# A change to a kernel

A Trainium2 kernel in raw Bass. Each change is traced through the code before it is run; then its result is given, and at the end why.

## The inputs

From the reference program:

~~~python
kernel_name = 'mk_conv_seq_d4_conv_nhwc512_r4_fe2bd6'
~~~

The reference program's inputs, by name, type and shape:

~~~text
x: float32 [8, 16, 16, 128]
L0_conv_Wq: float32 [128, 16]
L0_conv_bq: float32 [16]
L0_conv_Wk: float32 [128, 16]
L0_conv_bk: float32 [16]
L0_conv_Wv: float32 [128, 128]
L0_conv_bv: float32 [128]
L0_conv_gamma: float32 [1]
L1_conv_w1: float32 [2, 8, 16, 16]
L1_conv_b1: float32 [2, 8, 16]
L1_conv_w2: float32 [2, 8, 16, 16]
L1_conv_b2: float32 [2, 8, 16]
L2_conv_Wq: float32 [128, 16]
L2_conv_bq: float32 [16]
L2_conv_Wk: float32 [128, 16]
L2_conv_bk: float32 [16]
L2_conv_Wv: float32 [128, 128]
L2_conv_bv: float32 [128]
L2_conv_gamma: float32 [1]
L3_conv_gn_gamma: float32 [128]
L3_conv_gn_beta: float32 [128]
L3_conv_wq: float32 [128, 128]
L3_conv_bq: float32 [128]
L3_conv_wk: float32 [128, 128]
L3_conv_bk: float32 [128]
L3_conv_wv: float32 [128, 128]
L3_conv_bv: float32 [128]
L3_conv_wo: float32 [128, 128]
L3_conv_bo: float32 [128]
~~~

## The kernel

This version passes the check below. Parts that the changes do not touch are left out, as marked.

~~~python
from collections import namedtuple
from contextlib import ExitStack
import numpy as np
import concourse.bass as bass
from concourse import mybir
BATCH, HEIGHT, WIDTH, C = 8, 16, 16, 128
TOKENS = HEIGHT * WIDTH
TILE = 128
TILES = TOKENS // TILE
LAYERS = 4
MIXER, NORMED = 1, 3
CQ = C // 8
CV = C + 1
BLOCKS, BS = 8, 16
GROUPS = 32
SHRINK = 0.01
WARM_UP = 3
EPS = 1e-6
# ... lines 19 to 45 left out
def shape_constants():
# ... lines 47 to 62 left out
    half_average = np.kron(np.eye(GROUPS), np.full((size, size), 0.5 / size))
    return {
        "ident": eye, "cas": cas(np.outer(c, c), C), "forward": np.hstack(forward),
        "backward": np.hstack(backward), "mask": mask, "half_average": half_average,
    }
CONSTANTS = ["cas", "forward", "backward", "mask", "half_average"]
CONSTANT_WIDTHS = [C, FREQ, TILES * TILE, C, C]
# ... lines 70 to 76 stand in the diff
    return job is not None and job.layer != MIXER
def mixes(job):
    return job is not None and job.layer == MIXER
def scales(job):
    return attends(job) and job.layer > MIXER
def is_plain(job):
    return attends(job) and job.layer != NORMED
def by_age(now, plain, normed):
    if is_plain(job_at(now, plain)):
        return job_at(now, plain)
    last = job_at(now, normed)
    return last if last is not None and last.layer == NORMED else None
def plain_pair(job):
    return is_plain(job) and job.image % PAIR == 0
# ... lines 91 to 100 stand in the diff
    return job.image // PAIR
HC = C // 2
HC = C // 2
GROUP = 32
# ... lines 105 to 116 stand in the diff
    ALU = mybir.AluOpType
    ACT = mybir.ActivationFunctionType
    ctx = ExitStack()
    with ctx:
        def sb(name, shape):
            return ctx.enter_context(nc.sbuf_tensor(name, shape, fp32))
        def sem(name):
            return ctx.enter_context(nc.semaphore(name))
        ident_columns = sb("ident_columns", [C, C + len(COLUMNS)])
        ident = ident_columns[:, 0:C]
        column = {n: ident_columns[:, C + k:C + k + 1] for k, n in enumerate(COLUMNS)}
        constants = sb("constants", [C, sum(CONSTANT_WIDTHS)])
        at, views = 0, {}
# ... lines 130 to 134 left out
        values = sb("values", [C, 3 * C])
        blocks = sb("blocks", [C, 2, 3, BS])
        layer3 = sb("layer3", [C, 4 * C + 1])
# ... lines 138 to 148 left out
        y_bias = sb("y_bias", [C, 2])
# ... lines 150 to 154 left out
        stream = sb("stream", [C, BATCH, TOKENS])
# ... lines 156 to 161 left out
        probs = sb("probs", [TILE, 2, TILES, TOKENS])
        total = sb("total", [TILE, 2, TILES])
        inverse = sb("inverse", [TILE, 4, TILES])
        probs_t = sb("probs_t", [TILE, 2, TILES, TOKENS])
# ... lines 166 to 169 left out
        y_top = sb("y_top", [C, 2, TOKENS])
# ... lines 171 to 186 left out
        banks = ctx.enter_context(nc.psum_tensor("banks", [128, 8, 512], fp32))
        def half(job):
            return job.image % 2
# ... lines 190 to 195 left out
        def energy_pair(job, tile):
            at, column_at = QUARTER_BANKS[2 * tile], half(job) * TILE
            return banks[:, at:at + 2, column_at:column_at + TILE]
        u_bank, z_bank = banks[:, 2, 0:TOKENS], banks[:, 2, 0:FREQ]
# ... lines 200 to 211 stand in the diff
        values_loaded = sem("values_loaded")
        blocks_loaded = sem("blocks_loaded")
        constants_loaded = sem("constants_loaded")
        layer3_loaded = sem("layer3_loaded")
# ... lines 216 to 223 stand in the diff
        halves_made = sem("halves_made")
        diagonal_ready = sem("diagonal_ready")
        mixer_ready = sem("mixer_ready")
        pool_constants = sem("pool_constants")
        u_psum, u_ready = sem("u_psum"), sem("u_ready")
        v_psum, v_ready = sem("v_psum"), sem("v_ready")
        energy_psum, negated_ready = sem("energy_psum"), sem("negated_ready")
        probs_ready, inverse_ready = sem("probs_ready"), sem("inverse_ready")
        scaled_ready = sem("scaled_ready")
        probs_t_psum, probs_t_ready = sem("probs_t_psum"), sem("probs_t_ready")
        mixed_psum = sem("mixed_psum")
        layer_done = {n: sem(f"layer_done{n}") for n in range(LAYERS)}
# ... lines 236 to 239 left out
        y_psum, y_top_ready, y_ready = sem("y_psum"), sem("y_top_ready"), sem("y_ready")
        g_psum, g_ready = sem("g_psum"), sem("g_ready")
        back_psum, turned_ready = sem("back_psum"), sem("turned_ready")
        stats_ready, mean_sum_ready = sem("stats_ready"), sem("mean_sum_ready")
        group_mean_psum, group_mean_ready = sem("group_mean_psum"), sem("group_mean_ready")
        spread_steps, spread_ready = sem("spread_steps"), sem("spread_ready")
        variance_psum, group_var_ready = sem("variance_psum"), sem("group_var_ready")
# ... lines 247 to 263 left out
        def flat(t):
            return t.rearrange("p t k -> p (t k)")
# ... lines 266 to 272 left out
        def load_x(engine, k):
            begin, end = X_LOADS[k]
            at = TILES * C
            engine.dma_start(rows[:, begin:end].rearrange("p b t c -> p (b t c)"),
                             x_rows_d[:, begin * at:end * at]).then_inc(x_loaded[k], 16)
        def store(engine, i, at, tokens):
            engine.dma_start(out[:, i, at:at + tokens],
                             stream[:, i, at:at + tokens]).then_inc(stored, 16)
        @block.sync
        def _(sp):
            sp.dma_start(plain[:, :, :, :], plain_d).then_inc(plain_loaded, 16)
            for k in range(len(XT_LOADS)):
                load_xt(sp, k)
            sp.dma_start(blocks[:, :, :, :], blocks_d).then_inc(blocks_loaded, 16)
            sp.dma_start(constants[:, :], constants_d).then_inc(constants_loaded, 16)
# ... lines 288 to 294 stand in the diff
        def _(pool):
            def attention_rows():
# ... lines 297 to 366 left out
            def activate_other(job):
# ... lines 368 to 371 left out
                for side in range(2):
                    own = slice(side * HC, (side + 1) * HC)
# ... lines 374 to 377 left out
            def normalize(job):
                i = job.image
                pool.wait_ge(scale_steps, (i // PAIR + 1) * 4)
                if i >= 4:
                    pool.wait_ge(energy_psum, nth(job) - 4)
                pool.tensor_scalar(normed[:, i % 4, :], stream[:, i, :], gn_scale[:, i:i + 1],
                                   gn_shift[:, i:i + 1], ALU.mult, ALU.add).then_inc(
                                       normed_ready, 1)
            def slot(now):
# ... lines 387 to 399 stand in the diff
            pool.memset(minus_half[:, :], -0.5).then_inc(pool_constants, 1)
# ... lines 401 to 407 stand in the diff
            def small_products(b, wq_t, bk_wk_t, bq, bq_rows):
                bk, wk_t = bk_wk_t[:, 0:1], bk_wk_t[:, 1:C + 1]
# ... lines 410 to 417 stand in the diff
                if name == "weights3":
                    pe.wait_ge(layer3_loaded, 16)
                    pe.wait_ge(ident_loaded, 16)
                    pe.wait_ge(rows3_ready, 2)
                    mm = small_products(b, layer3[:, 0:C], layer3[:, C:2 * C + 1], column["bq3"],
                                        bq3_rows[:, :])
                elif name == "values3":
                    mm = nc.tensor.matmul(b[:, 0:C], wv_t, wo, start=True, stop=True)
                elif name == "bias3":
                    mm = nc.tensor.matmul(b[:, 0:C], bv3_rows[:, :], wo, start=True, stop=True)
                elif name == "mixer0":
                    pe.wait_ge(diagonal_ready, 7)
                    mm = nc.tensor.matmul(b[:, 0:C], cas, diagonal[:, 0, 0], start=True, stop=True)
                elif name == "mixer1":
                    mm = nc.tensor.matmul(b[:, 0:C], cas, diagonal[:, 1, 0], start=True, stop=True)
                elif name == "mixer2":
                    mm = nc.tensor.matmul(b[:, 0:C], a2_t, i_plus_b[:, :], start=True, stop=True)
                else:
                    nc.tensor.matmul(b[:, 0:C], b2_t, i_plus_b[:, :], start=True, stop=False)
# ... lines 437 to 451 stand in the diff
                    pe.wait_ge(u_ready, nth(job) - 1)
                for i in range(PAIR):
                    wait_channels_first(pe, Job(job.layer, job.image + i))
                    source = channels_first(Job(job.layer, job.image + i))
                    for which in range(2):
                        for group in range(GROUPED):
                            tile = group % TILES if which else group // TILES
                            at = group * GROUP
                            mm = nc.tensor.matmul(
                                qk_bank[at:at + GROUP, which, i],
                                plain[:, job.layer // 2, which],
                                source[:, tile * TILE:(tile + 1) * TILE], start=True, stop=True)
# ... lines 464 to 469 stand in the diff
                    mm = nc.tensor.matmul(value_bank[:, tile * CV:(tile + 1) * CV],
                                          channels_first(job)[:, tile * TILE:(tile + 1) * TILE],
                                          vw[NORMED][:, :], start=True, stop=True)
                mm.then_inc(v_psum, 1)
            def values_of_pair(job):
                if job.image == 0:
                    pe.wait_ge(weights_ready[job.layer], 2)
                if job == Job(MIXER + 1, 0):
# ... lines 478 to 483 stand in the diff
                        mm = nc.tensor.matmul(plain_value_bank[:, i, tile],
                                              source[:, tile * TILE:(tile + 1) * TILE],
                                              vw[job.layer][:, 0:C], start=True, stop=True)
                mm.then_inc(v_psum, PAIR)
            def energies(job):
                pe.wait_ge(u_ready, nth(job))
                if job.image == 0:
                    pe.wait_ge(negated_ready, (nth(job) - 1) * TILES)
                for tile in range(TILES):
                    mm = nc.tensor.matmul(
                        energy_bank(job)[:, tile * TOKENS:(tile + 1) * TOKENS],
                        u[:, half(job), tile, :], channels_first(job), start=True, stop=True)
                mm.then_inc(energy_psum, 1)
            def energies_of_pair(job):
# ... lines 498 to 503 stand in the diff
                for i in range(PAIR):
                    for group in range(GROUPED):
                        own = slice(group * GROUP, group * GROUP + CQ)
                        mm = nc.tensor.matmul(
# ... lines 508 to 524 stand in the diff
                    pe.wait_ge(ready, before + tile + 1)
                    for m in range(TILES):
                        at = m * TOKENS + tile * TILE
                        mm = nc.tensor.transpose(
                            probs_t_bank[:, at:at + TILE],
                            probs[:, half(job), tile, m * TILE:(m + 1) * TILE], ident)
                mm.then_inc(probs_t_psum, 1)
            def mix_values(job):
                pe.wait_ge(probs_t_ready, nth(job))
                pe.wait_ge(v_ready, nth(job))
                n, i = job
                if i > 0:
                    pe.wait_ge(layer_done[n], i)
                elif n == NORMED:
                    pe.wait_ge(layer_done[n - 1], BATCH)
                elif n == MIXER + 1:
                    pe.wait_ge(layer_done[MIXER], BATCH)
                values_of = v[:, i]
                if n == 0:
                    for tile in range(TILES):
                        for m in range(TILES):
                            mm = nc.tensor.matmul(
                                mixed_bank[:, tile * C:(tile + 1) * C],
                                probs_t[:, half(job), m, tile * TILE:(tile + 1) * TILE],
                                values_of[:, m, 0:C], start=(m == 0), stop=(m == TILES - 1))
                else:
                    for m in range(TILES):
                        mm = nc.tensor.matmul(mixed_bank, values_of[:, m, 0:C],
# ... lines 553 to 564 stand in the diff
                    pairs = HALF[tile]
                    mm = nc.tensor.matmul(sums_and_differences[:, :, at:at + pairs],
                                          rows[:, i, tile, :],
                                          halves(views["forward"][:, 2 * at:2 * (at + pairs)]),
                                          start=True, stop=True)
                    at += pairs
                mm.then_inc(z_psum, 1)
# ... lines 572 to 584 left out
            def second_product(job):
                i = job.image
                pe.wait_ge(act_ready, (i + 1) * 2)
# ... lines 588 to 602 stand in the diff
                            start=True, stop=True)
                mm.then_inc(y_psum, 1)
            def backward_channels(job):
# ... lines 606 to 618 stand in the diff
            def turn(job):
                i = job.image
                if i >= BATCH - PAIR:
# ... lines 622 to 627 stand in the diff
                    at = TOKENS + tile * TILE
                    nc.tensor.transpose(result_bank(job)[:, at:at + TILE], rows[:, i, tile, :],
                                        ident)
            def backward_tokens(job):
                i = job.image
                pe.wait_ge(g_ready, i + 1)
                for tile in range(TILES):
                    mm = nc.tensor.matmul(result_bank(job)[:, tile * TILE:(tile + 1) * TILE],
                                          g[:, half(job), tile, :],
                                          views["backward"][:, tile * TILE:(tile + 1) * TILE],
                                          start=True, stop=True)
# ... lines 639 to 699 stand in the diff
                act.wait_ge(u_psum, nth(job))
                nc.scalar.activation(flat(u[:, half(job)]), u_bank, ACT.Identity,
                                     bias=uw[:, C:C + 1]).then_inc(u_ready, 1)
            def move_pair(job):
                act.wait_ge(u_psum, nth(job) + PAIR - 1)
# ... lines 705 to 719 left out
            def move_probs(job):
                act.wait_ge(probs_t_psum, nth(job))
                nc.scalar.activation(flat(probs_t[:, half(job)]), probs_t_bank,
                                     ACT.Copy).then_inc(probs_t_ready, 1)
            def move_z(job):
                act.wait_ge(z_psum, job.image + 1)
                nc.scalar.activation(z[:, half(job)], z_bank, ACT.Copy).then_inc(z_ready, 1)
            def move_of_sums(job):
                act.wait_ge(w_psum, job.image + 1)
                nc.scalar.activation(of_sums[:, half(job)], w_bank[:, 0:SUMS],
# ... lines 730 to 740 stand in the diff
                nc.scalar.activation(turned[:, half(job)], result_bank(job)[:, TOKENS:2 * TOKENS],
                                     ACT.Copy).then_inc(turned_ready, 1)
            def slot(now):
                this, back1, back2, back3 = (job_at(now, k) for k in range(4))
# ... lines 745 to 760 left out
                if mixes(back3):
                    move_turned(back3)
            act.dma_start(ident_columns[:, :], ident_columns_d).then_inc(ident_loaded, 16)
# ... lines 764 to 777 stand in the diff
            def attention_weights(b):
                nc.vector.tensor_scalar(uw[:, :], b[:, 1:C + 2], -SCALE3, None,
                                        ALU.mult).then_inc(weights_ready[3], 1)
                nc.vector.tensor_scalar(vw[3][:, C:CV], b[:, 0:1], SCALE3, None,
                                        ALU.mult).then_inc(weights_ready[3], 1)
                nc.vector.tensor_scalar(vb[3][:, C:CV], b[:, C + 2:C + 3], SCALE3, None,
                                        ALU.mult).then_inc(weights_ready[3], 1)
            def gated_values(n):
                loaded = values0 if n == 0 else values
                gamma = column["gamma0" if n == 0 else "gamma2"]
                dve.wait_ge(values0_loaded if n == 0 else values_loaded, 16)
                nc.vector.tensor_scalar(vw[n][:, 0:C], loaded[:, 0:C], gamma, None,
# ... lines 790 to 798 stand in the diff
                    nc.vector.tensor_copy(vw[3][:, 0:C], b[:, 0:C]).then_inc(weights_ready[3], 1)
                elif name == "bias3":
                    dve.wait_ge(values_loaded, 16)
                    nc.vector.tensor_tensor(vb[3][:, 0:C], b[:, 0:C], values[:, 2 * C:3 * C],
                                            ALU.add).then_inc(weights_ready[3], 1)
                else:
# ... lines 805 to 807 left out
                    else:
                        at = (k - 2) * HC
                        nc.vector.tensor_copy(second[at:at + HC, 0], b[0:HC, 0:HC])
                        nc.vector.tensor_copy(second[at:at + HC, 1], b[HC:C, HC:C]).then_inc(
                            mixer_ready, 1)
                if name == "mixer3":
                    for k, sign in ((0, -1.0), (1, 1.0)):
                        nc.vector.tensor_scalar(y_bias[:, k:k + 1], b[:, C:C + 1], column["b2n"],
                                                sign * SHRINK, ALU.add, ALU.add).then_inc(
                                                    mixer_ready, 1)
                made = {"weights3": (weights_ready[3], 3), "values3": (weights_ready[3], 4),
# ... lines 819 to 825 stand in the diff
                dve.wait_ge(v_psum, nth(job))
                nc.vector.tensor_tensor(
                    v[:, job.image], value_bank.rearrange("p (t k) -> p t k", t=TILES),
                    vb[NORMED][:, :].unsqueeze(1).to_broadcast([TILE, TILES, CV]),
                    ALU.add).then_inc(v_ready, 1)
# ... lines 831 to 840 left out
            def negate_energies(job):
                if job.layer == NORMED:
                    dve.wait_ge(v_ready, nth(job))
                dve.wait_ge(energy_psum, nth(job) + (PAIR - 1 if plain_pair(job) else 0))
                for tile in range(TILES):
                    if is_plain(job):
                        nc.vector.tensor_scalar(
                            negated[:, half(job), tile, :].rearrange("p (t k) -> p t k", t=TILES),
                            energy_pair(job, tile), -1.0, FMAX, ALU.mult, ALU.min,
                            accum_out=lowest[:, half(job), tile:tile + 1]).then_inc(
                                negated_ready, 1)
                        continue
                    nc.vector.tensor_scalar(
                        negated[:, half(job), tile, :],
                        energy_bank(job)[:, tile * TOKENS:(tile + 1) * TOKENS],
                        v[:, job.image, tile, C:CV], FMAX, ALU.subtract, ALU.min,
                        accum_out=lowest[:, half(job), tile:tile + 1]).then_inc(negated_ready, 1)
            def invert_total(job, tile):
                dve.wait_ge(probs_ready, (nth(job) - 1) * TILES + tile + 1)
                nc.vector.reciprocal(inverse[:, job.image % 4, tile:tile + 1],
                                     total[:, half(job), tile:tile + 1]).then_inc(
                                         inverse_ready, 1)
            def add_residual(job):
                n, i = job
                dve.wait_ge(mixed_psum, nth(job))
                if n == 0:
                    if i in (X_LOADS[0][0], X_LOADS[1][0]):
                        dve.wait_ge(x_loaded[0 if i == 0 else 1], 16)
                    dve.wait_ge(inverse_ready, nth(job) * TILES)
                    for tile in range(TILES):
                        add = nc.vector.scalar_tensor_tensor(
                            rows[:, i, tile, :], mixed_bank[:, tile * C:(tile + 1) * C],
                            inverse[:, i % 4, tile:tile + 1], rows[:, i, tile, :], ALU.mult,
                            ALU.add)
                else:
                    if n == NORMED:
                        dve.wait_ge(normed_ready, i + 1)
# ... lines 878 to 883 stand in the diff
                nc.vector.bn_stats(stats[:, i].rearrange("p e s -> p (e s)"),
                                   stream[:, i, :]).then_inc(stats_ready, 1)
            def sum_means(pair):
                this = slice(pair * PAIR, (pair + 1) * PAIR)
                dve.wait_ge(stats_ready, (pair + 1) * PAIR)
# ... lines 889 to 913 stand in the diff
                dve.wait_ge(of_sums_ready, i + 1)
                if i >= 2:
# ... lines 916 to 921 left out
            def activate(job):
# ... lines 923 to 926 left out
                for side in range(2):
                    own = slice(side * HC, (side + 1) * HC)
# ... lines 929 to 931 left out
            def add_turned(job):
                i = job.image
                dve.wait_ge(back_psum, i + 1)
                dve.wait_ge(turned_ready, i + 1)
                nc.vector.tensor_tensor(stream[:, i, :], result_bank(job)[:, 0:TOKENS],
                                        turned[:, half(job)],
                                        ALU.add).then_inc(layer_done[MIXER], 1)
            def slot(now):
# ... lines 940 to 946 stand in the diff
                if moved_pair is not None:
# ... lines 948 to 955 stand in the diff
                    invert_total(weighed, 1)
                if mixed is not None:
                    add_residual(mixed)
                if mixes(back2):
# ... lines 960 to 969 left out
                if completed_pair(mixed) is not None:
                    sum_means(completed_pair(mixed))
                if mixes(back3):
# ... lines 973 to 985 stand in the diff
    a = {k: np.asarray(t) for k, t in inputs.items()}
    tables = {k: t.astype(np.float32) for k, t in shape_constants().items()}
# ... lines 988 to 1028 left out
~~~

## The check

Each version is built for the chip and then run in the instruction-level simulator with its race detector on. The run must end, and the outputs must be finite and agree with the reference within bounds. A version can fail by a data race, a semaphore race, a deadlock, NaN or inf, wrong values, a read of memory that it has not written, or a refusal by the build. The simulator fills memory that was never written with NaN and refuses most reads of bytes that still belong to an earlier tile. The race detector takes semaphore waits and drains, with what follows from them, as order. Queue order serves between TensorE's matmuls and transposes, except in the row-tile case below; on another engine it does not order a compute instruction's write after an earlier compute instruction's read, whatever the distance. It also counts as data races, when nothing orders them, two engines on one PSUM bank and 32-partition quadrant, reads included; two matmuls from different row tiles of one tiling mode into one bank and quadrant; and two Pool instructions in which different Q7 cores both read or both write the same 16 partitions, the cores being counted from each operand's start partition. A wait on an engine's compute instruction covers its earlier compute instructions. Most reads of SBUF or PSUM bytes last written under another tensor's name are refused, padding included.

## Change 1, to the kernel above

~~~diff
--- before.py
+++ after.py
@@ -70,7 +70,8 @@
 Job = namedtuple("Job", "layer image")
 JOBS = [Job(layer, image) for layer in range(LAYERS) for image in range(BATCH)]
 JOBS.insert(NORMED * BATCH, None)
-DRAIN = 3
+SLOTS = len(JOBS) + 1
+LAST = JOBS[-1]
 def job_at(slot, back):
     return JOBS[slot - back] if 0 <= slot - back < len(JOBS) else None
 def attends(job):
@@ -91,10 +92,9 @@
 def nth(job):
     before = job.layer - (job.layer > MIXER)
     return (0 if mixes(job) else before * BATCH) + job.image + 1
-PREPARED = {3: "weights3", 4: "values3", 5: "mixer0", 6: "mixer1", 7: "mixer2", 8: "mixer3",
-            9: "bias3"}
+PREPARED = {5: ["mixer0", "mixer1"], 7: ["mixer2", "mixer3"], 19: ["weights3", "values3"],
+            21: ["bias3"]}
 PAIR = 2
-MEANS_AT = 5
 def completed_pair(job):
     if job is None or job.layer != NORMED - 1 or job.image % PAIR != PAIR - 1:
         return None
@@ -105,12 +105,8 @@
 GROUPED = C // GROUP
 COLUMNS = ["b1k", "b1n", "b2k", "b2n", "gn_gamma", "gn_beta", "bq3", "bv3",
            "gamma0", "gamma2", "bq0", "bk0", "bq2", "bk2"]
-def sides_until(slot):
-    made = [now for now in PREPARED]
-    for pair in range(BATCH // PAIR):
-        last = (NORMED - 1) * BATCH + pair * PAIR + PAIR - 1
-        made += [last + MEANS_AT, last + MEANS_AT + 1]
-    return sum(now <= slot for now in made)
+def prepared_until(slot):
+    return sum(len(names) for now, names in PREPARED.items() if now <= slot)
 def build(nc, x_rows_d, x_t_d, ident_columns_d, constants_d, plain_d, values0_d, values_d,
           blocks_d, layer3_d, out):
     fp32 = mybir.dt.float32
@@ -200,12 +196,23 @@
         qk_bank = banks[:, 2, :].rearrange("p (w i t) -> p w i t", w=2, i=PAIR)
         value_bank, w_bank = banks[:, 3, 0:TILES * CV], banks[:, 3, 0:FREQ]
         plain_value_bank = banks[:, 3, :].rearrange("p (i t c) -> p i t c", i=PAIR, t=TILES)
-        mixed_bank, g_bank = banks[:, 4, 0:TOKENS], banks[:, 4, 0:TOKENS]
-        probs_t_bank, y_bank = banks[:, 5, :], banks[:, 5, 0:TOKENS]
-        prepared_bank = banks[:, 5, 0:C + 3]
-        mean_bank, variance_bank = banks[:, 5, 0:PAIR], banks[:, 5, PAIR:2 * PAIR]
+        mixed_bank, probs_t_bank = banks[:, 4, 0:TOKENS], banks[:, 5, :]
+        def prepared_strip(k):
+            return banks[:, 2, k * TOKENS:k * TOKENS + C + 3]
+        def mean_bank(pair):
+            return banks[:, 3 if pair < 2 else 6, 0:PAIR]
+        def variance_bank(pair):
+            return banks[:, 2 if pair == 0 else 7, 0:PAIR]
+        def g_bank(job):
+            return banks[:, 7 if job.image == 0 else 4, 0:TOKENS]
+        def y_bank(job):
+            return banks[:, half(job), 0:TOKENS]
         def result_bank(job):
             return banks[:, 4 if job.image >= BATCH - PAIR else 6 + half(job), :]
+        def last_turned_bank(tile):
+            return banks[:, 6 + tile, 0:TOKENS].rearrange("p (m t) -> p m t", m=TILES)
+        def last_mixed_bank(tile):
+            return banks[:, 2 + tile, 0:TILE]
         ident_loaded = sem("ident_loaded")
         plain_loaded = sem("plain_loaded")
         values0_loaded = sem("values0_loaded")
@@ -216,8 +223,11 @@
         xt_loaded = [sem(f"xt_loaded{k}") for k in range(len(XT_LOADS))]
         x_loaded = [sem(f"x_loaded{k}") for k in range(len(X_LOADS))]
         stored = sem("stored")
+        last_scaled, last_turned_psum = sem("last_scaled"), sem("last_turned_psum")
+        last_turned_ready, last_mixed = sem("last_turned_ready"), sem("last_mixed")
+        last_done = sem("last_done")
         warm_up_ready = sem("warm_up_ready")
-        side_psum, side_taken = sem("side_psum"), sem("side_taken")
+        strip_psum, strip_taken = sem("strip_psum"), sem("strip_taken")
         weights_ready = {n: sem(f"weights_ready{n}") for n in (0, 2, 3)}
         weights_parts = {0: 2, 2: 2, 3: 5}
         rows3_ready = sem("rows3_ready")
@@ -288,7 +298,7 @@
             for i in range(BATCH - 1):
                 sp.wait_ge(layer_done[NORMED], i + 1)
                 store(sp, i, 0, TOKENS)
-            sp.wait_ge(layer_done[NORMED], BATCH)
+            sp.wait_ge(last_done, 1)
             store(sp, BATCH - 1, 0, TILE)
             sp.wait_ge(stored, (BATCH + 1) * 16)
         @block.gpsimd
@@ -387,13 +397,13 @@
                 this, ahead, weighed = job_at(now, 0), job_at(now, -1), by_age(now, 2, 1)
                 scale_pair = completed_pair(job_at(now, 6))
                 spread_pair = completed_pair(job_at(now, 5))
+                if ahead is not None and ahead.layer == NORMED:
+                    normalize(ahead)
                 if spread_pair is not None:
                     channel_spreads(spread_pair)
                 if scale_pair is not None:
                     norm_scales(scale_pair)
-                if ahead is not None and ahead.layer == NORMED:
-                    normalize(ahead)
-                if scales(weighed):
+                if scales(weighed) and weighed != LAST:
                     scale_probs(weighed)
                 if mixes(this):
                     activate_other(this)
@@ -401,7 +411,7 @@
             attention_rows()
             mixer_matrices()
             pool.wait_ge(pool_constants, 1)
-            for now in range(len(JOBS) + DRAIN):
+            for now in range(SLOTS):
                 slot(now)
         @block.tensor
         def _(pe):
@@ -410,8 +420,8 @@
                 nc.tensor.matmul(b[:, 0:C + 1], wq_t, bk_wk_t, start=True, stop=True)
                 nc.tensor.matmul(b[:, C + 1:C + 2], wk_t, bq, start=True, stop=True)
                 return nc.tensor.matmul(b[:, C + 2:C + 3], bq_rows, bk, start=True, stop=True)
-            def prepare(name):
-                b = prepared_bank
+            def prepare(name, k):
+                b = prepared_strip(k)
                 wv_t, wo = layer3[:, 2 * C + 1:3 * C + 1], layer3[:, 3 * C + 1:4 * C + 1]
                 cas = views["cas"]
                 a2, a2_t, b2_t = diagonal[:, 0, 1], diagonal[:, 0, 2], diagonal[:, 1, 2]
@@ -437,15 +447,18 @@
                     nc.tensor.matmul(b[:, 0:C], ident, a2, start=False, stop=True)
                     mm = nc.tensor.matmul(b[:, C:C + 1], i_plus_b[:, :], column["b2k"],
                                           start=True, stop=True)
-                mm.then_inc(side_psum, 1)
+                mm.then_inc(strip_psum, 1)
             def project_u(job):
                 wait_channels_first(pe, job)
                 pe.wait_ge(u_ready, nth(job) - 1)
                 if job.image == 0:
+                    pe.wait_ge(group_var_ready, 1)
                     pe.wait_ge(weights_ready[NORMED], 1)
                 nc.tensor.matmul(u_bank, uw[:, 0:C], channels_first(job), start=True,
                                  stop=True).then_inc(u_psum, 1)
-            def project_pair(job):
+            def project_pair(job, now):
+                if prepared_until(now):
+                    pe.wait_ge(strip_taken, prepared_until(now))
                 if job == Job(MIXER + 1, 0):
                     pe.wait_ge(z_ready, BATCH)
                 elif job.image > 0:
@@ -464,6 +477,7 @@
                 mm.then_inc(u_psum, PAIR)
             def project_v(job):
                 if job.image == 0:
+                    pe.wait_ge(group_mean_ready, 2)
                     pe.wait_ge(weights_ready[NORMED], 5)
                 pe.wait_ge(v_ready, nth(job) - 1)
                 for tile in range(TILES):
@@ -478,6 +492,8 @@
                     pe.wait_ge(first_ready, BATCH)
                 elif job.image > 0:
                     pe.wait_ge(v_ready, nth(job) - 1)
+                if job == Job(NORMED - 1, BATCH - PAIR):
+                    pe.wait_ge(group_mean_ready, 1)
                 for i in range(PAIR):
                     source = channels_first(Job(job.layer, job.image + i))
                     for tile in range(TILES):
@@ -498,6 +514,7 @@
                 pe.wait_ge(u_ready, nth(job) + PAIR - 1)
                 if job == Job(MIXER + 1, 0):
                     pe.wait_ge(layer_done[MIXER], BATCH - PAIR)
+                    pe.wait_ge(y_ready, BATCH)
                 elif job.image > 0:
                     pe.wait_ge(negated_ready, (nth(job) - 1) * TILES)
                 at = job.image // PAIR % 2
@@ -508,17 +525,11 @@
                             energy_quarter(Job(job.layer, job.image + i), group),
                             qk[own, at, 0, i], qk[own, at, 1, i], start=True, stop=True)
                 mm.then_inc(energy_psum, PAIR)
-            def transpose_probs(job, now):
+            def transpose_probs(job):
                 if job == JOBS[0]:
                     pe.wait_ge(ident_loaded, 16)
-                if job == Job(MIXER + 1, 0):
-                    pe.wait_ge(y_ready, BATCH)
-                elif job == Job(0, BATCH - 1):
-                    pe.wait_ge(y_ready, 1)
-                elif nth(job) > 1:
+                if nth(job) > 1:
                     pe.wait_ge(probs_t_ready, nth(job) - 1)
-                if sides_until(now):
-                    pe.wait_ge(side_taken, sides_until(now))
                 ready = scaled_ready if scales(job) else probs_ready
                 before = (nth(job) - 1 - (BATCH if scales(job) else 0)) * TILES
                 for tile in range(TILES):
@@ -553,12 +564,33 @@
                                               probs_t[:, half(job), m, :],
                                               start=(m == 0), stop=(m == TILES - 1))
                 mm.then_inc(mixed_psum, 1)
+            def transpose_last(tile):
+                if tile == 0:
+                    pe.wait_ge(turned_ready, BATCH)
+                    pe.wait_ge(group_var_ready, BATCH // PAIR)
+                pe.wait_ge(last_scaled, tile + 1)
+                for m in range(TILES):
+                    mm = nc.tensor.transpose(
+                        last_turned_bank(tile)[:, m],
+                        probs[:, half(LAST), tile, m * TILE:(m + 1) * TILE], ident)
+                mm.then_inc(last_turned_psum, 1)
+            def mix_last(tile):
+                pe.wait_ge(last_turned_ready, tile + 1)
+                pe.wait_ge(u_ready, nth(LAST))
+                pe.wait_ge(v_ready, nth(LAST))
+                for m in range(TILES):
+                    mm = nc.tensor.matmul(
+                        last_mixed_bank(tile), v[:, LAST.image, m, 0:C],
+                        probs_t[:, half(LAST), m, tile * TILE:(tile + 1) * TILE],
+                        start=(m == 0), stop=(m == TILES - 1))
+                mm.then_inc(last_mixed, 1)
             def forward_tokens(job):
                 i = job.image
                 pe.wait_ge(layer_done[0], i + 1)
                 if i == 0:
                     pe.wait_ge(constants_loaded, 16)
                     pe.wait_ge(u_ready, BATCH)
+                    pe.wait_ge(strip_taken, prepared_until(BATCH))
                 sums_and_differences = halves(z_bank)
                 at = 0
                 for tile in range(TILES):
@@ -588,15 +620,14 @@
                 pe.wait_ge(other_act_ready, (i + 1) * 2)
                 if i == 0:
                     pe.wait_ge(mixer_ready, 6)
-                    pe.wait_ge(probs_t_ready, BATCH - 1)
-                    pe.wait_ge(side_taken, len(PREPARED))
+                if i < 2:
+                    pe.wait_ge(negated_ready, BATCH * TILES)
                 else:
-                    pe.wait_ge(probs_t_ready, BATCH)
-                    pe.wait_ge(y_ready, i)
+                    pe.wait_ge(y_ready, i - 1)
                 skip = FIXED // 2
                 for tile, (at, step) in enumerate(((0, SUMS + skip), (HALF[0], SUMS))):
                     for side in range(2):
-                        o = y_bank[side * HC:(side + 1) * HC, tile * TILE:(tile + 1) * TILE]
+                        o = y_bank(job)[side * HC:(side + 1) * HC, tile * TILE:(tile + 1) * TILE]
                         mm = nc.tensor.matmul(
                             halves(o), second[:, side],
                             strided(hidden[:, half(job), side], at, step, TILE // 2),
@@ -606,13 +637,15 @@
                 i = job.image
                 pe.wait_ge(y_ready, i + 1)
                 if i == 0:
+                    pe.wait_ge(negated_ready, BATCH * TILES)
+                elif i == 1:
                     pe.wait_ge(layer_done[0], BATCH)
-                elif i > 1:
+                else:
                     pe.wait_ge(g_ready, i)
                 if i == BATCH - 1:
                     pe.wait_ge(layer_done[MIXER], i)
                 for tile in range(TILES):
-                    mm = nc.tensor.matmul(g_bank[:, tile * C:(tile + 1) * C],
+                    mm = nc.tensor.matmul(g_bank(job)[:, tile * C:(tile + 1) * C],
                                           y[:, half(job), tile * TILE:(tile + 1) * TILE],
                                           views["cas"], start=True, stop=True)
                 mm.then_inc(g_psum, 1)
@@ -622,6 +655,7 @@
                     pe.wait_ge(g_ready, i + 1)
                 if i < 2:
                     pe.wait_ge(negated_ready, BATCH * TILES)
+                    pe.wait_ge(g_ready, 1)
                 else:
                     pe.wait_ge(layer_done[MIXER], i - 1)
                 for tile in range(TILES):
@@ -639,61 +673,77 @@
                 mm.then_inc(back_psum, 1)
             def group_means(pair):
                 pe.wait_ge(mean_sum_ready, pair + 1)
-                nc.tensor.matmul(mean_bank, views["half_average"],
+                if pair < 2:
+                    pe.wait_ge(v_ready, (BATCH + BATCH - PAIR) + pair * PAIR)
+                elif pair > 2:
+                    pe.wait_ge(group_mean_ready, pair)
+                nc.tensor.matmul(mean_bank(pair), views["half_average"],
                                  mean_sum[:, pair * PAIR:(pair + 1) * PAIR],
-                                 start=True, stop=True).then_inc(side_psum, 1)
+                                 start=True, stop=True).then_inc(group_mean_psum, 1)
             def group_variances(pair):
                 pe.wait_ge(spread_ready, pair + 1)
-                nc.tensor.matmul(variance_bank, views["half_average"],
+                if pair == 0:
+                    pe.wait_ge(u_ready, 2 * BATCH)
+                else:
+                    pe.wait_ge(negated_ready, 2 * BATCH * TILES)
+                    pe.wait_ge(group_var_ready, pair)
+                nc.tensor.matmul(variance_bank(pair), views["half_average"],
                                  spread[:, pair * PAIR:(pair + 1) * PAIR],
-                                 start=True, stop=True).then_inc(side_psum, 1)
+                                 start=True, stop=True).then_inc(variance_psum, 1)
             def slot(now):
                 this, back1, back2, back3 = (job_at(now, k) for k in range(4))
                 mean_pair, variance_pair = (completed_pair(job_at(now, k)) for k in (5, 6))
+                if plain_pair(back2):
+                    energies_of_pair(back2)
                 if mixes(this):
                     forward_tokens(this)
-                if plain_pair(back2):
-                    energies_of_pair(back2)
-                if by_age(now, 1, 1) and not is_plain(back1):
+                if attends(back1) and not is_plain(back1) and back1 != LAST:
                     energies(back1)
                 if plain_pair(this):
-                    project_pair(this)
+                    project_pair(this, now)
                 if attends(this) and not is_plain(this):
                     project_u(this)
                 if plain_pair(back1):
                     values_of_pair(back1)
-                if sides_until(now) > sides_until(now - 1) and by_age(now - 1, 3, 2):
-                    pe.wait_ge(probs_t_ready, nth(by_age(now - 1, 3, 2)))
                 if mean_pair is not None:
                     group_means(mean_pair)
                 if variance_pair is not None:
                     group_variances(variance_pair)
                 if now in PREPARED:
-                    if sides_until(now - 1):
-                        pe.wait_ge(side_taken, sides_until(now - 1))
-                    prepare(PREPARED[now])
+                    pe.wait_ge(u_ready, nth(this))
+                    for k, name in enumerate(PREPARED[now]):
+                        prepare(name, k)
+                if mixes(back2) and by_age(now, 4, 3):
+                    second_product(back2)
                 if by_age(now, 4, 3):
                     mix_values(by_age(now, 4, 3))
                 if mixes(back3):
                     backward_channels(back3)
-                if mixes(back2):
+                if mixes(back2) and not by_age(now, 4, 3):
                     second_product(back2)
                 if mixes(this):
                     first_product(this)
                 if attends(this) and not is_plain(this):
                     project_v(this)
+                if this == LAST:
+                    energies(this)
                 if mixes(back3):
                     turn(back3)
                     backward_tokens(back3)
                 if by_age(now, 3, 2):
-                    transpose_probs(by_age(now, 3, 2), now)
+                    transpose_probs(by_age(now, 3, 2))
             pe.wait_ge(warm_up_ready, 1)
             for _ in range(WARM_UP):
                 nc.tensor.matmul(banks[:, 0, 0:TOKENS], warm_up[:, 0:C], warm_up[:, :],
                                  start=True, stop=True)
             pe.wait_ge(plain_loaded, 16)
-            for now in range(len(JOBS) + DRAIN):
+            for now in range(SLOTS):
                 slot(now)
+            for tile in range(TILES):
+                transpose_last(tile)
+            mix_values(JOBS[-2])
+            for tile in range(TILES):
+                mix_last(tile)
         @block.scalar
         def _(act):
             def move_u(job):
@@ -730,11 +780,11 @@
                                      ACT.Copy).then_inc(of_sums_ready, 1)
             def shrink_top(job):
                 act.wait_ge(y_psum, job.image + 1)
-                nc.scalar.activation(y_top[:, half(job)], y_bank, ACT.Relu,
+                nc.scalar.activation(y_top[:, half(job)], y_bank(job), ACT.Relu,
                                      bias=y_bias[:, 0:1]).then_inc(y_top_ready, 1)
             def move_g(job):
                 act.wait_ge(g_psum, job.image + 1)
-                nc.scalar.activation(flat(g[:, half(job)]), g_bank,
+                nc.scalar.activation(flat(g[:, half(job)]), g_bank(job),
                                      ACT.Copy).then_inc(g_ready, 1)
             def move_turned(job):
                 act.wait_ge(back_psum, job.image + 1)
@@ -764,14 +814,22 @@
             act.wait_ge(warm_up_ready, 1)
             nc.scalar.activation(act_warm[:, :], warm_up[:, 0:1], ACT.Exp)
             act.dma_start(values0[:, :], values0_d).then_inc(values0_loaded, 16)
-            load_x(act, 0)
-            act.dma_start(values[:, :], values_d).then_inc(values_loaded, 16)
-            act.dma_start(layer3[:, :], layer3_d).then_inc(layer3_loaded, 16)
-            load_x(act, 1)
             act.wait_ge(ident_loaded, 16)
-            for now in range(len(JOBS) + DRAIN):
+            for now in range(SLOTS):
                 slot(now)
-            act.wait_ge(layer_done[NORMED], BATCH)
+                if now == 0:
+                    load_x(act, 0)
+                    act.dma_start(values[:, :], values_d).then_inc(values_loaded, 16)
+                    load_x(act, 1)
+                if now == 3:
+                    act.dma_start(layer3[:, :], layer3_d).then_inc(layer3_loaded, 16)
+            move_probs(JOBS[-2])
+            for tile in range(TILES):
+                act.wait_ge(last_turned_psum, tile + 1)
+                nc.scalar.activation(probs_t[:, half(LAST), :, tile * TILE:(tile + 1) * TILE],
+                                     last_turned_bank(tile), ACT.Copy).then_inc(
+                                         last_turned_ready, 1)
+            act.wait_ge(last_done, 2)
             store(act, BATCH - 1, TILE, TILE)
         @block.vector
         def _(dve):
@@ -790,9 +848,9 @@
                                         ALU.mult).then_inc(weights_ready[n], 1)
                 nc.vector.tensor_scalar(vb[n][:, 0:C], loaded[:, C:2 * C], gamma,
                                         None, ALU.mult).then_inc(weights_ready[n], 1)
-            def take_prepared(name):
-                dve.wait_ge(side_psum, list(PREPARED.values()).index(name) + 1)
-                b = prepared_bank
+            def take_prepared(name, k, made_before):
+                dve.wait_ge(strip_psum, made_before + k + 1)
+                b = prepared_strip(k)
                 if name == "weights3":
                     attention_weights(b)
                 elif name == "values3":
@@ -819,7 +877,7 @@
                         "bias3": (weights_ready[3], 5), "mixer3": (mixer_ready, 6)}
                 ready, count = made.get(name, (mixer_ready, int(name[-1]) + 1))
                 dve.wait_ge(ready, count)
-                nc.vector.sem_inc(side_taken, 1)
+                nc.vector.sem_inc(strip_taken, 1)
             def move_v(job):
                 if job.image == 0:
                     dve.wait_ge(weights_ready[NORMED], 5)
@@ -878,6 +936,17 @@
                     add = nc.vector.tensor_tensor(stream[:, i, :], mixed_bank,
                                                   stream[:, i, :], ALU.add)
                 add.then_inc(layer_done[n], 1)
+            def scale_last(tile):
+                dve.wait_ge(inverse_ready, (nth(LAST) - 1) * TILES + tile + 1)
+                nc.vector.tensor_scalar(
+                    probs[:, half(LAST), tile, :], probs[:, half(LAST), tile, :],
+                    inverse[:, LAST.image % 4, tile:tile + 1], None, ALU.mult).then_inc(
+                        last_scaled, 1)
+            def add_last_residual(tile):
+                dve.wait_ge(last_mixed, tile + 1)
+                own = stream[:, LAST.image, tile * TILE:(tile + 1) * TILE]
+                nc.vector.tensor_tensor(own, last_mixed_bank(tile), own, ALU.add).then_inc(
+                    last_done, 1)
             def channel_stats(job):
                 i = job.image
                 dve.wait_ge(layer_done[NORMED - 1], i + 1)
@@ -889,25 +958,21 @@
                 nc.vector.tensor_tensor(mean_sum[:, this], stats[:, this, 0, 1],
                                         stats[:, this, 1, 1], ALU.add).then_inc(mean_sum_ready, 1)
             def move_means(pair):
-                dve.wait_ge(side_psum, len(PREPARED) + 2 * pair + 1)
+                dve.wait_ge(group_mean_psum, pair + 1)
                 nc.vector.tensor_copy(group_mean[:, pair * PAIR:(pair + 1) * PAIR],
-                                      mean_bank).then_inc(group_mean_ready, 1)
-                dve.wait_ge(group_mean_ready, pair + 1)
-                nc.vector.sem_inc(side_taken, 1)
+                                      mean_bank(pair)).then_inc(group_mean_ready, 1)
             def shifted_variance(pair):
-                dve.wait_ge(side_psum, len(PREPARED) + 2 * pair + 2)
+                dve.wait_ge(variance_psum, pair + 1)
                 nc.vector.tensor_scalar(group_var[:, pair * PAIR:(pair + 1) * PAIR],
-                                        variance_bank, EPS, None,
+                                        variance_bank(pair), EPS, None,
                                         ALU.add).then_inc(group_var_ready, 1)
-                dve.wait_ge(group_var_ready, pair + 1)
-                nc.vector.sem_inc(side_taken, 1)
             def shrink(job):
                 i = job.image
                 dve.wait_ge(y_top_ready, i + 1)
                 if i == 0:
                     dve.wait_ge(mixer_ready, 6)
                 nc.vector.scalar_tensor_tensor(
-                    y[:, half(job)], y_bank, y_bias[:, 1:2], y_top[:, half(job)], ALU.add,
+                    y[:, half(job)], y_bank(job), y_bias[:, 1:2], y_top[:, half(job)], ALU.add,
                     ALU.min).then_inc(y_ready, 1)
             def partners_results(job):
                 i = job.image
@@ -940,7 +1005,7 @@
                 this, back1, back2, back3 = (job_at(now, k) for k in range(4))
                 moved_pair, shifted_pair = (completed_pair(job_at(now, k)) for k in (5, 6))
                 weighed, mixed = by_age(now, 2, 1), by_age(now, 4, 3)
-                if plain_pair(back2) or attends(weighed) and not is_plain(weighed):
+                if plain_pair(back2) or scales(weighed) and not is_plain(weighed):
                     negate_energies(weighed)
                 if plain_pair(back1):
                     move_pair_of_v(back1)
@@ -948,8 +1013,8 @@
                     move_means(moved_pair)
                 if shifted_pair is not None:
                     shifted_variance(shifted_pair)
-                if now in PREPARED:
-                    take_prepared(PREPARED[now])
+                for k, name in enumerate(PREPARED.get(now, [])):
+                    take_prepared(name, k, prepared_until(now - 1))
                 if weighed is not None:
                     invert_total(weighed, 0)
                 if plain_pair(weighed):
@@ -973,13 +1038,23 @@
                     add_turned(back3)
                 if plain_pair(back2):
                     negate_energies(back1)
+                if this == LAST:
+                    negate_energies(this)
                 if now == 6:
                     gated_values(2)
             nc.vector.memset(warm_up[:, :], 0.0).then_inc(warm_up_ready, 1)
             dve.wait_ge(ident_loaded, 16)
             gated_values(0)
-            for now in range(len(JOBS) + DRAIN):
+            for now in range(len(JOBS)):
                 slot(now)
+            for tile in range(TILES):
+                invert_total(LAST, tile)
+                scale_last(tile)
+                if tile == 0:
+                    add_residual(JOBS[-3])
+            add_residual(JOBS[-2])
+            for tile in range(TILES):
+                add_last_residual(tile)
 def kernel(**inputs):
     import concourse.bacc as bacc
     from concourse.bass_utils import run_bass_kernel_spmd
~~~

### Trace

1. The diff, hunk by hunk.
- `DRAIN` gives way to `SLOTS` = 34 and `LAST` = `JOBS[32]` = Job(3,7).
- `PREPARED` holds lists at slots 5, 7, 19, 21; `prepared_until` replaces `sides_until`.
- Banks: strips in 2; means in 3 or 6; variances in 2 or 7; g in 7 or 4; y in 0 or 1; last transposes in 6, 7; last mixes in 2, 3.
- Semaphores: five `last_*`, `strip_psum`, `strip_taken`; SP waits on `last_done`.
- Pool: `normalize` first, no scaling of `LAST`, 34 slots.
- PE: `prepare(name, k)`; new waits in the projections, energies, `forward_tokens`, `second_product`, `backward_channels`, `turn`, means and variances; waits removed from `transpose_probs`; slot reordered; tail added.
- ACT: new banks, loads moved after slots 0 and 3, tail added.
- DVE: `take_prepared(name, k, made_before)`, `scale_last`, `add_last_residual`, 33 slots, tail.

2. Indices. `JOBS[0:8]` is layer 0, 8 to 15 the mixer, 16 to 23 layer 2, 24 is None, 25 to 32 layer 3. `prepared_until` is 0 up to slot 4, 2 from slot 5, 4 from 7, 6 from 19, 7 from 21.

3. Does anything stop the run before slot 5? ACT issues `load_x(act, 0)`, `values` and `load_x(act, 1)` after its slot 0. The first `add_residual` is in DVE slot 4 and waits `x_loaded[0]`, which ACT has issued by then. `layer3` loads after ACT slot 3, and PE waits `layer3_loaded` only in slot 19. Pool's setup lines are left out. The printed lines form no cycle here.

4. Strip geometry. `banks[:, 2, k * TOKENS:k * TOKENS + C + 3]` gives columns 0 to 130 for k = 0 and 256 to 386 for k = 1. Both fit in 512 columns, both lie in bank 2, both cover all four quadrants.

5. First write into bank 2 against the qk move. PE slot 5 has `this` = Job(0,5) and runs `pe.wait_ge(u_ready, nth(this))` with 6. `project_pair` of Job(0,4) wrote bank 2 in slot 4, and count 6 is ACT's move of that pair. That wait orders the overwrite.

6. The two strips against each other, slot 5. PE runs `for k, name in enumerate(PREPARED[now]): prepare(name, k)`.
- k = 0, "mixer0": waits `diagonal_ready` 7, matmul into columns 0 to 127, `strip_psum` becomes 1.
- k = 1, "mixer1": no wait in its branch, matmul into columns 256 to 383, `strip_psum` becomes 2.
DVE runs `take_prepared("mixer0", 0, 0)`, whose wait is `dve.wait_ge(strip_psum, made_before + k + 1)`, that is 1, and then reads strip 0.
Is that read ordered with the "mixer1" matmul? From PE to DVE: count 1 covers only "mixer0". The earlier DVE wait of this slot is in `move_pair_of_v(back1)` for Job(0,4), and `values_of_pair` stands before `prepare` on PE. From DVE to PE: the old `pe.wait_ge(side_taken, sides_until(now - 1))` is removed, and PE next waits on `strip_taken` in `project_pair` of slot 6. Lines 805 to 807 are left out; they are unchanged and so cannot name the new `strip_psum`. The Trainium skill, PSUM — Partial Sum Buffer, states that two engines collide on one bank and quadrant even at disjoint columns. A TensorE write and a VectorE read of bank 2 stand with no order in either direction: a data race.

7. The same pattern later. Slot 7: DVE waits `strip_psum` 3 and runs `tensor_copy(second[at:at + HC, 0], b[0:HC, 0:HC])` on strip 0, while PE issues the three "mixer3" matmuls into columns 256 to 384 with no printed wait. Slot 19: `attention_weights(b)` reads after count 5 while "values3" writes strip 1. Slot 21 has one name only and is free of it.

8. Reuse of bank 2 after the strips. `project_pair` waits `strip_taken` 2 in slot 6, 6 in slot 20, 7 in slot 22. `forward_tokens` of image 0 waits 4. Each `sem_inc(strip_taken, 1)` follows a wait on the reading instruction's own semaphore, so these overwrites are covered.

9. Means and variances. Pairs complete at jobs 17, 19, 21, 23; means fall in slots 22, 24, 26, 28, variances in 23, 25, 27, 29.
- Mean 0, bank 3, waits `v_ready` 14, the values of Job(2,4); `values_of_pair` of Job(2,6) waits `group_mean_ready` 1.
- Mean 1 waits 16; `project_v` of image 0 waits `group_mean_ready` 2.
- Variance 0, bank 2, waits `u_ready` 16; `project_u` waits `group_var_ready` 1.
- Variance 1, bank 7, waits `negated_ready` 32 in slot 25, which also precedes mean 2 in bank 6. Mean 3 waits `group_mean_ready` 3.
`QUARTER_BANKS` and `energy_bank` are left out. Every printed reuse has its wait.

10. Mixer banks. `second_product` of images 0 and 1 waits `negated_ready` 16; the last layer-0 negation ends DVE slot 8. Later images wait `y_ready` i − 1, the same half. g of image 0 sits in bank 7, and `turn` waits `g_ready` 1 before image 1 writes there. g of image 1 waits `layer_done[0]` 8 for bank 4. `energies_of_pair` of Job(2,0) waits `y_ready` 8 before taking banks 0 and 1 back.

11. Pool order. `normalize` of image 0 runs in slot 24 and needs `scale_steps` 4, made in slot 23. Image 6 runs in slot 30 and needs 16, made in slot 29. No wait points forward in the queue.

12. Tail. PE slot 33 mixes `JOBS[30]` and transposes `JOBS[31]`. DVE ends its loop having added `JOBS[29]`, then adds `JOBS[-3]` and `JOBS[-2]`, so `layer_done[NORMED]` reaches 7, which SP's loop needs. `scale_last` waits `inverse_ready` 47 and 48. Each tile has its own bank, 6 or 7 and 2 or 3, and `mix_last` waits `u_ready` and `v_ready` 24. The ACT copy into `probs_t[:, 1]` waits `last_turned_psum`, which covers the earlier mix of `JOBS[30]`. Nine stores give the 144 that SP expects. `energies(LAST)` now precedes the transpose of `JOBS[30]`, which reads `probs[:, 1]`; the ACT lines that order the exponential of `LAST` are left out.

13. Legality. The new matmul outputs are at most 129 columns inside one bank; each new DVE instruction takes at most one PSUM input; Pool touches no PSUM. SBUF does not grow, and five semaphores are added. No printed line gives the build a ground to refuse.

14. Weighing. The bank 2 conflict of step 6 is missing its order on every schedule and is met in slot 5, ahead of its repeats in slots 7 and 19 and far ahead of the open point in the tail. No deadlock or unwritten read shows before it. The run should fail by a data race between the "mixer1" matmul and the DVE read of strip 0.

Verdict before the run: it fails with a data race (chance of passing: 6 in 100).

### Result

The version failed with a data race.

~~~text
PsumBankConflict: PSUM bank conflict (core 0): DVE READ(banks) and the earlier PE WRITE(banks) both use PSUM bank 2, partitions 0-31, and nothing orders them: the earlier instruction is PE instruction #93 and engine DVE is only synchronized with PE instructions through #92.
Prior Instruction I-396 :  PE Matmult out=[dt.float32@banks_set+1280:[[4096, 128], [1, 128]]] in=[dt.float32@diagonal_set+384:[[768, 128], [1, 128]], dt.float32@constants_set:[[900, 128], [1, 128]]] start_tensor_calc=True stop_tensor_calc=True tile_size=(128, 128) tile_position=(0, 0)  update:S[strip_psum]++1
Current Instruction I-1539 : DVE TensorCopy wait:S[strip_psum]>=1 out=[dt.float32@mixer_set:[[256, 128], [1, 128]]] in=[dt.float32@banks_set+1024:[[4096, 128], [1, 128]]]  update:S[mixer_ready]++1
~~~

## Trying a fix

Step 6 found it: I-396, PE instruction #93, is the "mixer1" write at bank 2; I-1539 is the DVE read of strip 0 after `strip_psum` 1, covering PE only through #92. Waiting for all the slot's strips also mends slots 7 and 19 of step 7.

~~~diff
--- before.py
+++ after.py
@@ -849,6 +849,6 @@
                 nc.vector.tensor_scalar(vb[n][:, 0:C], loaded[:, C:2 * C], gamma,
                                         None, ALU.mult).then_inc(weights_ready[n], 1)
-            def take_prepared(name, k, made_before):
-                dve.wait_ge(strip_psum, made_before + k + 1)
+            def take_prepared(name, k, made_by_now):
+                dve.wait_ge(strip_psum, made_by_now)
                 b = prepared_strip(k)
                 if name == "weights3":
@@ -1015,5 +1015,5 @@
                     shifted_variance(shifted_pair)
                 for k, name in enumerate(PREPARED.get(now, [])):
-                    take_prepared(name, k, prepared_until(now - 1))
+                    take_prepared(name, k, prepared_until(now))
                 if weighed is not None:
                     invert_total(weighed, 0)
~~~

DVE now waits for counts 2, 4, 6 and 7 in slots 5, 7, 19 and 21, so every strip write precedes the first read. PE writes both strips without a printed wait on `strip_taken` between them, so no cycle appears. The next write to bank 2 already waits for `strip_taken`. The main risk is the tail, where the left-out ACT order must keep the exponential of `LAST` behind the transpose of `JOBS[30]`. Chance of passing: 83 in 100.

The patched version passed the check.

The check confirms that the wait closes the reported race and shows no second fault. The patched version was not run on a chip. The patch cures the fault: the strips stay packed in bank 2, and only the overlap of a strip's read with a later strip's matmul is given up. No run tested slots 7 and 19 alone. The forecast's tail risk was a guess at left-out ACT lines, which the check accepts unchanged.

## Why change 1 failed

The deciding rule is in the message and in the Trainium skill, PSUM — Partial Sum Buffer: two engines may not use one bank and quadrant at once, even at disjoint columns. The original kernel prepared one name per slot, and PE waited `side_taken` before the next.

On a chip (not run) an overlap raises `PSUM_COLLISION` and can give the reader wrong data, by the same page.

The trace in hindsight. Step 6 decided it and named the reported pair. The read itself stood in left-out lines, which the message shows as a `TensorCopy`. Steps 3, 9 and 12 rested partly on left-out lines (Pool's setup, `QUARTER_BANKS`, ACT's exponential). The patched version leaves those places unchanged, so the checker accepts them, the open point on `probs[:, 1]` included; that settles nothing about the chip. The repeats of step 7 were not reported, since the run stopped earlier; the patched version waits 4 and 6 there and lacks them.

To carry over. When a change packs several matmul results into one PSUM bank at different columns, check each PE write to that bank and quadrant against each read there by another engine: either the reader's semaphore count covers the write, or the write waits until the read is done. Covering only the write of the columns that are read is not enough.
